# A change to a kernel

A Trainium2 kernel in raw Bass. Each change is traced through the code before it is run; then its result is given, and at the end why.

## The inputs

The reference program's inputs, by name, type and shape:

~~~text
x: float32 [8, 256, 256]
cond_256: float32 [8, 64]
L0_cond_Wq: float32 [256, 256]
L0_cond_Wk: float32 [256, 256]
L0_cond_Wv: float32 [256, 256]
L0_cond_Wo: float32 [256, 256]
L0_cond_g1w: float32 [256, 64]
L0_cond_g1b: float32 [256]
L0_cond_b1w: float32 [256, 64]
L0_cond_b1b: float32 [256]
L0_cond_g2w: float32 [256, 64]
L0_cond_g2b: float32 [256]
L0_cond_b2w: float32 [256, 64]
L0_cond_b2b: float32 [256]
L0_cond_gate_w: float32 [1024, 256]
L0_cond_hid_w: float32 [1024, 256]
L0_cond_out_w: float32 [256, 1024]
~~~

## The kernel

This version passes the check below. Parts that the changes do not touch are left out, as marked.

~~~python
from contextlib import ExitStack
import concourse.bass as bass
from concourse import mybir
F32 = mybir.dt.float32
F32R = mybir.dt.float32r
I32 = mybir.dt.int32
ALU = mybir.AluOpType
ACT = mybir.ActivationFunctionType
AX = mybir.AxisListType
P = 128
B, T, D = 8, 256, 256
HEADS, DH = 16, 16
HIDDEN = 1024
DT = 64
KT = D // P
TT = T // P
HT = HIDDEN // P
SLOTS = HEADS // 2
GROUPS = 4
CHUNKS = 8
EPS = 1e-6
QSCALE = 1.0 / 4.0
# ... lines 23 to 29 stand in the diff
NEWTON_STEPS = 3 + 4 * NEWTONS
class Step:
    def __init__(self, i, parity, looped):
        self.i, self.parity, self.looped = i, parity, looped
        inside = (lambda b: True) if looped else (lambda b: 0 <= b < B)
        self.a = i + 2 if inside(i + 2) else None
# ... lines 36 to 39 left out
        self.first = not looped and i == -2
    def at(self, i):
        return not self.looped and self.i == i
def steps(engine, emit):
    for i in range(-2, LOOP_FROM):
        emit(Step(i, i % 2, False))
    with engine.Fori(LOOP_FROM // 2, LOOP_TO // 2) as pair:
        for u in range(2):
            emit(Step(pair * 2 + u, u, True))
    for i in range(LOOP_TO, B + 2):
        emit(Step(i, i % 2, False))
F_START = 1
STORE_START = 16
def layer_kernel(nc, x_t, cond_t, cond_w, cond_b, w_attn, w_gate, w_hid, w_out, consts, score_rows, out_t):
    ctx = ExitStack()
    with ctx:
# ... lines 56 to 61 left out
        x_sb = sb("x_sb", [P, KT, B * T])
# ... lines 63 to 65 left out
        ident, rows_lo, rows_hi = const_sb[:, 0:P], const_sb[:, P:P + 1], const_sb[:, P + 1:P + 2]
# ... lines 67 to 80 left out
        norm_sq = norm_y = norm_x
        h_hi, h_lo = sb("h_hi", [P, 2, KT, T], F32R), sb("h_lo", [P, 2, KT, T], F32R)
        g_hi, g_lo = sb("g_hi", [P, KT, T], F32R), sb("g_lo", [P, KT, T], F32R)
        qk = sb("qk", [P, KT, 4, T], F32R)
        Q_HI, Q_LO, K_HI, K_LO = range(4)
        stack = [sb(f"stack{n}", [P, SLOTS, 2, T], F32R) for n in range(2)]
        v_aug = [sb(f"v_aug{n}", [P, TT, 2, SLOTS, 32]) for n in range(2)]
        m_raw = sb("m_raw", [P, TT, 2, SLOTS])
        m_split = sb("m_split", [P, TT, 2, 2, SLOTS], F32R)
        m_rows = sb("m_rows", [32, T])
        probs = sb("probs", [P, 2, 2, 2, T])
        on_hi, on_lo = sb("on_hi", [P, 2, T], F32R), sb("on_lo", [P, 2, T], F32R)
        s_pack = sb("s_pack", [P, 2, T])
        o_norm = s_pack
# ... lines 95 to 98 left out
        act_f, s_bcast, x1 = place(0, 0, 4), place(0, 4, 2), place(0, 6, 2)
        resid = raw[1][:, 0:4 * T].rearrange("p (b a t) -> p b a t", b=2, t=T)
        y_sb, o_pack = place(1, 4, 2), place(1, 6, 2)
        th, o_part, s_part = place(2, 0, 2), place(2, 2, 2), place(2, 4, 2)
        s_recip = s_part
        s_ps = pb("s_ps", [P, 2, 2, T])
        st_ps = pb("st_ps", [P, 2, 2, T])
        o_ps = pb("o_ps", [P, 2, 2, T])
        dense = [pb(f"dense{n}", [P, 2, T]) for n in range(2)]
        x_loaded = [sem(f"x_loaded{n}") for n in range(3)]
        cond_loaded, const_loaded, score_rows_loaded = sem("cond_loaded"), sem("const_loaded"), sem("score_rows_loaded")
# ... lines 110 to 114 left out
        squares = [sem(f"squares{n}") for n in range(2)]
# ... lines 116 to 122 left out
        norm_hi = [sem(f"norm_hi{n}") for n in range(2)]
        norm_lo = [sem(f"norm_lo{n}") for n in range(2)]
        q_done, k_done, v_done = sem("q_done"), sem("k_done"), sem("v_done")
        qk_hi_ready, qk_lo_ready, v_ready = sem("qk_hi_ready"), sem("qk_lo_ready"), sem("v_ready")
        stack_loaded = [sem(f"stack_loaded{n}") for n in range(GROUPS)]
        scores_done, maxed, m_hi_ready, m_split_ready = sem("scores_done"), sem("maxed"), sem("m_hi_ready"), sem("m_split_ready")
        m_turned, m_rows_ready, m_loaded = sem("m_turned"), sem("m_rows_ready"), sem("m_loaded")
        scores_t_done, exp_done, pv_done = sem("scores_t_done"), sem("exp_done"), sem("pv_done")
        o_parts_ready, o_packed, s_spread, s_inverted, o_normed = (
            sem("o_parts_ready"), sem("o_packed"), sem("s_spread"), sem("s_inverted"), sem("o_normed"))
        on_hi_ready, on_lo_ready = sem("on_hi_ready"), sem("on_lo_ready")
        wo_done, x1_ready, resid_ready = sem("wo_done"), sem("x1_ready"), sem("resid_ready")
        f1_done, tanh_ready, silu_ready, act_ready = sem("f1_done"), sem("tanh_ready"), sem("silu_ready"), sem("act_ready")
        act_hi_ready, act_lo_ready, f2_done, y_ready, y_stored = (
            sem("act_hi_ready"), sem("act_lo_ready"), sem("f2_done"), sem("y_ready"), sem("y_stored"))
# ... lines 138 to 143 left out
        def tokens(b):
            return bass.ds(b * T, T)
        def norm_buffer_free(engine, st, n):
            if n == 0 and (st.looped or st.a >= 2):
                engine.wait_ge(v_done, st.a - 1)
# ... lines 149 to 152 left out
        def _(sp):
            def load_x(n, lo, hi):
                sp.dma_start(x_sb[:, :, lo * T:hi * T], x_t[:, :, lo * T:hi * T]).then_inc(x_loaded[n], 16)
            load_x(0, 0, 1)
            for counts in (act_ready, act_hi_ready, act_lo_ready, y_ready):
                sp.sem_inc(counts, F_START)
            sp.sem_inc(y_stored, STORE_START)
# ... lines 160 to 170 left out
            def stack_group(st, g):
                if st.c is not None:
                    sp.wait_ge(scores_t_done, CHUNKS * st.c + 2 * g + 2)
                if st.first and g == 0:
                    sp.wait_ge(filled, FILLS)
                if g == 0:
                    sp.wait_ge(qk_lo_ready, 2 * (st.a + 1))
                dst = stack[st.parity]
                sp.dma_start(dst[3:P:4, 2 * g:2 * g + 2, 0, :].bitcast(F32), zero_rows[:, :].unsqueeze(1).broadcast_to([32, 2, T])).then_inc(stack_loaded[g], 16)
                for sl in range(2):
                    slot = 2 * g + sl
                    j = slot % 4
                    src = qk[32 * j:32 * j + 32, slot // 4, :, :].bitcast(F32)
                    for r, pair in enumerate((src[:, Q_HI:K_HI + 1:2, :], src[:, Q_LO:K_HI + 1, :], src[:, Q_HI:K_LO + 1:3, :])):
                        sp.dma_start(dst[r:P:4, slot, :, :].bitcast(F32), pair).then_inc(stack_loaded[g], 16)
            def emit(st):
# ... lines 187 to 189 left out
                if st.s is not None:
                    sp.wait_ge(m_rows_ready, st.s + 1)
                    sp.dma_start(stack[1 - st.parity][3:P:4, :, 0, :].bitcast(F32),
                                 m_rows[:, :].unsqueeze(1).broadcast_to([32, SLOTS, T])).then_inc(m_loaded, 16)
# ... lines 194 to 199 left out
                if st.f is not None:
                    sp.wait_ge(y_ready, F_START + st.f + 1)
                    sp.dma_start(out_t[:, :, tokens(st.f)], y_sb).then_inc(y_stored, 16)
            steps(sp, emit)
            sp.wait_ge(y_stored, STORE_START + 16 * B)
        @block.tensor
        def _(pe):
# ... lines 207 to 232 left out
            def stats(st, n, b):
                d = dense_bank(st, STAT1 if n == 0 else STAT2)
                pe.wait_ge(square_sums[n], b + 1)
                product(d[:, 0, :], [(mean_w[:, :], norm_sum[n][:, :])]).then_inc(stats_done[n], 1)
# ... lines 237 to 243 left out
            def values(st):
                d = dense_bank(st, VV)
                h = 1 - st.parity
                for t in range(TT):
                    tok = slice(t * P, t * P + P)
                    last = product(d[:, t, :], three(lambda k: h_hi[:, h, k, tok], lambda k: h_lo[:, h, k, tok],
                                                     lambda k: attn_hi[:, k, 2 * D:3 * D], lambda k: attn_lo[:, k, 2 * D:3 * D],
                                                     range(KT)))
                last.then_inc(v_done, 1)
            def scores(st, chunk):
                g, half = chunk // 2, chunk % 2
                if half == 0:
                    pe.wait_ge(stack_loaded[g], 16 * STACK_DMAS * (st.s + 1))
                pe.wait_ge(maxed, CHUNKS * st.s + chunk)
                buf = stack[1 - st.parity]
                for sl in range(2):
                    for par in range(2):
                        win = slice(64 * par, 64 * par + 64)
                        last = product(s_ps[:, par, sl, :], [(buf[win, 2 * g + sl, 0, half * P:half * P + P],
                                                              buf[win, 2 * g + sl, 1, :])])
                last.then_inc(scores_done, 1)
            def scores_t(st, chunk):
                g, half = chunk // 2, chunk % 2
                if chunk == 0:
                    pe.wait_ge(m_loaded, 16 * (st.c + 1))
                pe.wait_ge(exp_done, CHUNKS * st.c + chunk)
                buf = stack[st.parity]
                for sl in range(2):
                    for par in range(2):
                        win = slice(64 * par, 64 * par + 64)
                        last = product(st_ps[:, par, sl, :], [(buf[win, 2 * g + sl, 1, half * P:half * P + P],
                                                               buf[win, 2 * g + sl, 0, :])])
                last.then_inc(scores_t_done, 1)
            def probs_v(st, chunk):
                g, half = chunk // 2, chunk % 2
                if chunk == 0:
                    pe.wait_ge(v_ready, 2 * (st.c + 1))
                    pe.wait_ge(o_packed, 2 * st.c)
                pe.wait_ge(exp_done, CHUNKS * st.c + chunk + 1)
                for j in range(4):
                    last = nc.tensor.matmul(o_ps[32 * j:32 * j + 32, g // 2, g % 2, :],
                                            v_aug[st.parity][:, half, g % 2, 4 * (g // 2) + j, :],
                                            probs[:, chunk % 2, j % 2, j // 2, :], start=(half == 0), stop=(half == 1))
                last.then_inc(pv_done, 1)
            def max_rows(st):
                d = dense_bank(st, MT)
                pe.wait_ge(m_split_ready, st.s + 1)
                for t in range(TT):
                    lhs = m_split[:, t, :, :, :].rearrange("p a b s -> p (a b s)").bitcast(F32)
                    last = product(d[0:32, 0, t * P:t * P + P], [(lhs, ident)])
                last.then_inc(m_turned, 1)
            def out_proj(st):
                d = dense_bank(st, WO)
                pe.wait_ge(on_hi_ready, st.n + 1)
                pe.wait_ge(on_lo_ready, st.n + 1)
                for m in range(KT):
                    last = product(d[:, m, :], three(columns(attn_hi, 3 * D + m * P), columns(attn_lo, 3 * D + m * P),
                                                     lambda k: on_hi[:, k, :], lambda k: on_lo[:, k, :], range(2)))
                last.then_inc(wo_done, 1)
            def ffn_up(st, m, unit):
                d = dense_bank(st, unit)
                if m == 0:
                    pe.wait_ge(norm_hi[1], st.f + 1)
                    pe.wait_ge(norm_lo[1], st.f + 1)
                for half, (hi, lo) in enumerate(((gate_hi, gate_lo), (hid_hi, hid_lo))):
                    last = product(d[:, half, :], three(columns(hi, m * P), columns(lo, m * P),
                                                        lambda k: g_hi[:, k, :], lambda k: g_lo[:, k, :], range(KT)))
                last.then_inc(f1_done, 1)
            down = {}
            def ffn_down(st, part):
                if part == 0:
                    down["bank"] = dense_bank(st, F2)
                if part < 2:
                    pe.wait_ge(act_hi_ready, F_START + HT * st.f + 4 * (part + 1))
                    pe.wait_ge(act_lo_ready, F_START + HT * st.f + 4 * (part + 1))
# ... lines 319 to 324 left out
                if part == 3:
                    last.then_inc(f2_done, 1)
            pe.wait_ge(cond_loaded, 16 * 3)
            for n in range(4 * KT):
                last = product(s_ps[:, 0, 0, n * B:n * B + B], [(cw_sb[:, n // KT, (n % KT) * P:(n % KT) * P + P], ct_sb[:, :])])
            last.then_inc(gb_product, 1)
            pe.wait_ge(filled, FILLS)
            pe.wait_ge(const_loaded, 16)
            def emit(st):
                A, S, C, N, F = (b is not None for b in (st.a, st.s, st.c, st.n, st.f))
# ... lines 335 to 371 stand in the diff
                        pe.wait_ge(w_lo_done[ATTN], 1)
# ... lines 373 to 434 stand in the diff
            act.dma_start(ct_sb[:, :], cond_t).then_inc(cond_loaded, 16)
            act.dma_start(cw_sb[:, :, :], cond_w).then_inc(cond_loaded, 16)
            act.dma_start(cb_sb[:, :], cond_b).then_inc(cond_loaded, 16)
            act.dma_start(const_sb[:, :], consts).then_inc(const_loaded, 16)
            def split_hi(w):
                act.wait_ge(w_loaded[w], 16)
                nc.scalar.activation(w_hi_sb[w][:, :, :], raw_view(w), ACT.Copy).then_inc(w_hi_done[w], 1)
            def norm_round(st, n, b):
                dst = h_hi[:, st.parity, :, :] if n == 0 else g_hi[:, :, :]
                act.wait_ge(norm_ready[n], 2 * (b + 1))
                norm_buffer_free(act, st, n)
                nc.scalar.activation(dst, norm_y[n][:, :, :], ACT.Copy).then_inc(norm_hi[n], 1)
            def exps(st, chunk):
                act.wait_ge(scores_t_done, CHUNKS * st.c + chunk + 1)
                if chunk >= 2 or st.looped or st.c > 0:
                    act.wait_ge(pv_done, CHUNKS * st.c + chunk - 1)
                nc.scalar.activation(probs[:, chunk % 2, :, :, :], st_ps[:, :, :, :], ACT.Exp).then_inc(exp_done, 1)
            def tanh(st, m):
                act.wait_ge(f1_done, HT * st.f + m + 1)
                act.wait_ge(act_ready, F_START + HT * st.f + max(m - 1, 0))
                bank = dense[UP_UNITS[m] % 2]
                nc.scalar.activation(th[:, m % 2, :], bank[:, 0, :], ACT.Tanh, scale=0.5).then_inc(tanh_ready, 1)
# ... lines 457 to 481 stand in the diff
                    exps(st, 1)
# ... lines 483 to 545 stand in the diff
                    split_hi(HID)
                    split_hi(OUT)
            steps(act, emit)
        @block.vector
        def _(dve):
            def split_lo(w):
                dve.wait_ge(w_hi_done[w], 1)
                nc.vector.tensor_tensor(w_lo_sb[w][:, :, :], raw_view(w), w_hi_sb[w][:, :, :].bitcast(F32),
                                        ALU.subtract).then_inc(w_lo_done[w], 1)
            def stats_turn(st, n, b):
                bank = (STAT1 if n == 0 else STAT2) % 2
                dve.wait_ge(stats_done[n], b + 1)
                dve.wait_ge(newton_step[n], NEWTON_STEPS * b)
                nc.vector.transpose(norm_tr[n][:, :, :].rearrange("p a c -> p (a c)"), dense[bank][:, 0, :]) \
                    .then_inc(stats_turned[n], 1)
                dve.wait_ge(stats_turned[n], b + 1)
                nc.vector.tensor_scalar(newton[n][:, 3, :], norm_tr[n][:, :, 0], EPS, None, ALU.add).then_inc(newton_step[n], 1)
                dve.wait_ge(newton_step[n], NEWTON_STEPS * b + 1)
                nc.vector.tensor_scalar(newton[n][:, 0, :], newton[n][:, 3, :], -0.5, None, ALU.mult).then_inc(newton_step[n], 1)
                nc.vector.tensor_scalar(newton[n][:, 1, :].bitcast(I32), newton[n][:, 3, :].bitcast(I32), -0.5, RSQRT_MAGIC,
                                        ALU.mult, ALU.add).then_inc(newton_step[n], 1)
            def normalise(st, n, b):
# ... lines 568 to 572 left out
                dve.wait_ge(norm_hi[n], b)
                dve.wait_ge(norm_lo[n], b)
                src = x_sb[:, :, tokens(b)] if n == 0 else x1[:, :, :]
                nc.vector.tensor_tensor(norm_x[n][:, :, :], src, norm_inv[:, :].unsqueeze(1).broadcast_to([P, KT, T]),
                                        ALU.mult).then_inc(x_scaled[n], 1)
                dve.wait_ge(x_scaled[n], b + 1)
                for k in range(KT):
                    scale = gb[:, (2 * n) * KT + k, bass.ds(b, 1)]
                    shift = gb[:, (2 * n + 1) * KT + k, bass.ds(b, 1)]
                    nc.vector.tensor_scalar(norm_y[n][:, k, :], norm_x[n][:, k, :], scale, shift, ALU.mult, ALU.add) \
                        .then_inc(norm_ready[n], 1)
            def maxima(st, chunk):
                g, half = chunk // 2, chunk % 2
                dve.wait_ge(scores_done, CHUNKS * st.s + chunk + 1)
                nc.vector.tensor_reduce(m_raw[:, half, :, 2 * g:2 * g + 2], s_ps[:, :, :, :], AX.X, ALU.max).then_inc(maxed, 1)
            def gated(st, m):
                bank = UP_UNITS[m] % 2
                dve.wait_ge(tanh_ready, HT * st.f + m + 1)
                nc.vector.scalar_tensor_tensor(th[:, m % 2, :], th[:, m % 2, :], 1.0, dense[bank][:, 0, :], ALU.add, ALU.mult) \
                    .then_inc(silu_ready, 1)
                dve.wait_ge(silu_ready, HT * st.f + m + 1)
                dve.wait_ge(act_hi_ready, F_START + HT * st.f + max(m - 3, 0))
                dve.wait_ge(act_lo_ready, F_START + HT * st.f + max(m - 3, 0))
                nc.vector.tensor_tensor(act_f[:, m % 4, :], th[:, m % 2, :], dense[bank][:, 1, :], ALU.mult) \
                    .then_inc(act_ready, 1)
# ... lines 598 to 603 stand in the diff
            dve.wait_ge(cond_loaded, 16 * 3)
            nc.vector.tensor_tensor(gb[:, :, :], s_ps[:, 0, 0, 0:4 * KT * B].rearrange("p (a b) -> p a b", b=B),
                                    cb_sb[:, :].unsqueeze(2).broadcast_to([P, 4 * KT, B]), ALU.add).then_inc(gb_ready, 1)
            dve.wait_ge(gb_ready, 1)
            for n in range(3):
                dve.wait_ge(x_loaded[n], 16)
# ... lines 610 to 707 stand in the diff
                    split_lo(HID)
                    split_lo(OUT)
            steps(dve, emit)
        @block.gpsimd
        def _(pool):
            for n in range(2):
                nc.gpsimd.memset(v_aug[n][:, :, :, :, :], 1.0).then_inc(filled, 1)
# ... lines 715 to 718 left out
            def square_x(a):
                pool.wait_ge(norm_hi[0], a)
                pool.wait_ge(norm_lo[0], a)
                nc.gpsimd.tensor_tensor(norm_sq[0][:, :, :], x_sb[:, :, tokens(a)], x_sb[:, :, tokens(a)], ALU.mult) \
                    .then_inc(squares[0], 1)
                add_squares(0, a)
            def add_squares(n, b):
                pool.wait_ge(squares[n], b + 1)
                pool.wait_ge(stats_done[n], b)
                nc.gpsimd.tensor_tensor(norm_sum[n][:, :], norm_sq[n][:, 0, :], norm_sq[n][:, 1, :], ALU.add) \
                    .then_inc(square_sums[n], 1)
            def newtons(n, b):
                v_half, y, w = (newton[n][:, k, :] for k in range(3))
                step = 3
                for _ in range(NEWTONS):
                    for op in (lambda: nc.gpsimd.tensor_tensor(w, y, y, ALU.mult),
                               lambda: nc.gpsimd.tensor_tensor(w, w, v_half, ALU.mult),
                               lambda: nc.gpsimd.tensor_tensor(w, w, three_halves[:, :], ALU.add),
                               lambda: nc.gpsimd.tensor_tensor(y, y, w, ALU.mult)):
                        pool.wait_ge(newton_step[n], NEWTON_STEPS * b + step)
                        op().then_inc(newton_step[n], 1)
                        step += 1
            def norm_rest(st, n, b):
                hi, lo = (h_hi[:, st.parity], h_lo[:, st.parity]) if n == 0 else (g_hi, g_lo)
                pool.wait_ge(norm_hi[n], b + 1)
                norm_buffer_free(pool, st, n)
                nc.gpsimd.tensor_tensor(lo[:, :, :], norm_y[n][:, :, :], hi[:, :, :].bitcast(F32), ALU.subtract) \
                    .then_inc(norm_lo[n], 1)
            def act_rest(st, m):
# ... lines 748 to 753 stand in the diff
                    for w in range(4):
                        pool.wait_ge(w_lo_done[w], 1)
                if A:
                    square_x(st.a)
                    newtons(0, st.a)
# ... lines 759 to 789 stand in the diff
           L0_cond_g2w, L0_cond_g2b, L0_cond_b2w, L0_cond_b2b, L0_cond_gate_w, L0_cond_hid_w, L0_cond_out_w):
    import numpy as np
    import concourse.bacc as bacc
    from concourse.bass_utils import run_bass_kernel_spmd
    def contraction_major(w_t, tiles):
        return np.ascontiguousarray(w_t.reshape(tiles, P, -1).transpose(1, 0, 2))
    w = {k: np.asarray(v) for k, v in dict(q=L0_cond_Wq, k=L0_cond_Wk, v=L0_cond_Wv, o=L0_cond_Wo).items()}
    wv = w["v"].T.reshape(D, 2, 2, 4, DH).transpose(0, 2, 1, 3, 4).reshape(D, D)
    wo = w["o"].T.reshape(2, 2, 4, DH, D).transpose(0, 2, 1, 3, 4).reshape(D, D)
# ... lines 799 to 801 left out
    rows = np.arange(P) % 32 < DH
# ... lines 803 to 825 left out
~~~

## The check

Each version is built for the chip and then run in the instruction-level simulator with its race detector on. The run must end, and the outputs must be finite and agree with the reference within bounds. A version can fail by a data race, a semaphore race, a deadlock, NaN or inf, wrong values, a read of memory that it has not written, or a refusal by the build. The simulator fills memory that was never written with NaN and refuses most reads of bytes that still belong to an earlier tile.

## Change 1, to the kernel above

~~~diff
--- before.py
+++ after.py
@@ -23,7 +23,7 @@
 LOOP_FROM, LOOP_TO = 2, 6
 STACK_DMAS = 7
 RSQRT_MAGIC = float(0x5F3759DF)
-F1A, STAT1, F1B, F1C, F1D, QQ, KK, WO, F1E, F1F, VV, F1G, F1H, STAT2, MT, F2 = range(16)
+F1A, STAT1, F1B, F1C, F1D, VV, F1E, WO, QQ, KK, STAT2, F1F, F1G, F1H, MT, F2 = range(16)
 UP_UNITS = (F1A, F1B, F1C, F1D, F1E, F1F, F1G, F1H)
 FILLS = 5
 NEWTONS = 3
@@ -335,37 +335,50 @@
                 if st.at(1):
                     for w in (GATE, HID, OUT):
                         pe.wait_ge(w_lo_done[w], 1)
-                if C:
-                    scores_t(st, 0)
-                if F:
-                    ffn_up(st, 0, F1A)
-                if A:
-                    stats(st, 0, st.a)
                 if S:
                     if st.at(-1):
                         pe.wait_ge(gb_ready, 1)
                         pe.wait_ge(score_rows_loaded, 32)
                     scores(st, 0)
+                if F:
+                    ffn_up(st, 0, F1A)
+                if C:
+                    scores_t(st, 0)
+                if A:
+                    stats(st, 0, st.a)
+                if F:
+                    ffn_up(st, 1, F1B)
                 if C:
                     probs_v(st, 0)
-                if F:
-                    ffn_up(st, 1, F1B)
                 if S:
                     scores(st, 1)
                 if C:
                     scores_t(st, 1)
                 if F:
                     ffn_up(st, 2, F1C)
+                if C:
+                    probs_v(st, 1)
+                if F:
+                    ffn_up(st, 3, F1D)
                 if S:
                     scores(st, 2)
                 if C:
-                    probs_v(st, 1)
-                if F:
-                    ffn_up(st, 3, F1D)
-                if S:
+                    scores_t(st, 2)
+                if S:
+                    values(st)
                     scores(st, 3)
                 if C:
-                    scores_t(st, 2)
+                    probs_v(st, 2)
+                if F:
+                    ffn_up(st, 4, F1E)
+                if C:
+                    scores_t(st, 3)
+                if N:
+                    out_proj(st)
+                if S:
+                    scores(st, 4)
+                if C:
+                    probs_v(st, 3)
                 if A:
                     if st.first:
                         pe.wait_ge(w_hi_done[ATTN], 1)
@@ -373,62 +386,48 @@
                     pe.wait_ge(norm_hi[0], st.a + 1)
                     pe.wait_ge(norm_lo[0], st.a + 1)
                     project(st, QQ, 0, q_done)
-                if S:
-                    scores(st, 4)
-                if C:
-                    probs_v(st, 2)
+                if C:
+                    scores_t(st, 4)
                 if A:
                     project(st, KK, D, k_done)
                 if S:
                     scores(st, 5)
                 if C:
-                    scores_t(st, 3)
-                if N:
-                    out_proj(st)
+                    probs_v(st, 4)
+                if N:
+                    stats(st, 1, st.n)
+                if F:
+                    ffn_up(st, 5, F1F)
+                if C:
+                    scores_t(st, 5)
+                if F:
+                    ffn_up(st, 6, F1G)
                 if S:
                     scores(st, 6)
                 if C:
-                    probs_v(st, 3)
-                if F:
-                    ffn_up(st, 4, F1E)
+                    probs_v(st, 5)
+                if F:
+                    ffn_up(st, 7, F1H)
+                if C:
+                    scores_t(st, 6)
+                if F:
+                    ffn_down(st, 0)
                 if S:
                     scores(st, 7)
                 if C:
-                    scores_t(st, 4)
-                if F:
-                    ffn_up(st, 5, F1F)
-                if C:
-                    probs_v(st, 4)
-                if S:
-                    values(st)
-                if F:
-                    ffn_up(st, 6, F1G)
-                if C:
-                    scores_t(st, 5)
-                if F:
-                    ffn_up(st, 7, F1H)
-                if N:
-                    stats(st, 1, st.n)
-                if C:
-                    probs_v(st, 5)
+                    probs_v(st, 6)
+                if F:
+                    ffn_down(st, 1)
+                if C:
+                    scores_t(st, 7)
+                if F:
+                    ffn_down(st, 2)
                 if S:
                     max_rows(st)
-                if F:
-                    ffn_down(st, 0)
-                if C:
-                    scores_t(st, 6)
-                if F:
-                    ffn_down(st, 1)
-                if C:
-                    probs_v(st, 6)
-                if F:
-                    ffn_down(st, 2)
-                if C:
-                    scores_t(st, 7)
+                if C:
+                    probs_v(st, 7)
                 if F:
                     ffn_down(st, 3)
-                if C:
-                    probs_v(st, 7)
             steps(pe, emit)
         @block.scalar
         def _(act):
@@ -457,25 +456,52 @@
             def act_round(st, m):
                 act.wait_ge(act_ready, F_START + HT * st.f + m + 1)
                 nc.scalar.activation(act_hi[:, m, :], act_f[:, m % 4, :], ACT.Copy).then_inc(act_hi_ready, 1)
+            def o_parts(st):
+                act.wait_ge(pv_done, CHUNKS * (st.n + 1))
+                act.wait_ge(o_normed, 2 * st.n)
+                nc.scalar.activation(o_part[:, :, :], o_ps[:, :, 0, :], ACT.Identity, scale=rows_lo).then_inc(o_parts_ready, 1)
+                nc.scalar.activation(s_part[:, :, :], o_ps[:, :, 0, :], ACT.Identity, scale=rows_hi).then_inc(o_parts_ready, 1)
+            def q_round(st):
+                for g in range(GROUPS):
+                    act.wait_ge(stack_loaded[g], 16 * STACK_DMAS * st.a)
+                act.wait_ge(q_done, st.a + 1)
+                nc.scalar.activation(qk[:, :, Q_HI, :], dense[QQ % 2][:, :, :], ACT.Copy, scale=QSCALE).then_inc(qk_hi_ready, 1)
+            def k_round(st):
+                act.wait_ge(k_done, st.a + 1)
+                nc.scalar.activation(qk[:, :, K_HI, :], dense[KK % 2][:, :, :], ACT.Copy).then_inc(qk_hi_ready, 1)
+            def o_round(st):
+                act.wait_ge(o_normed, 2 * (st.n + 1))
+                act.wait_ge(wo_done, st.n)
+                nc.scalar.activation(on_hi[:, :, :], o_norm[:, :, :], ACT.Copy).then_inc(on_hi_ready, 1)
+            def square_x1(st):
+                act.wait_ge(x1_ready, st.n + 1)
+                act.wait_ge(norm_hi[1], st.n)
+                act.wait_ge(norm_lo[1], st.n)
+                nc.scalar.activation(norm_sq[1][:, :, :], x1[:, :, :], ACT.Square).then_inc(squares[1], 1)
+            def place_v(st):
+                act.wait_ge(v_done, st.s + 1)
+                if st.looped or st.s >= 2:
+                    act.wait_ge(pv_done, CHUNKS * (st.s - 1))
+                for e in range(2):
+                    src = dense[VV % 2][:, :, P * e:P * e + P].rearrange("p t (s d) -> p t s d", d=DH)
+                    dst = v_aug[1 - st.parity][:, :, e, :, DH * e:DH * e + DH]
+                    nc.scalar.activation(dst, src, ACT.Copy).then_inc(v_ready, 1)
             def emit(st):
                 A, S, C, N, F = (b is not None for b in (st.a, st.s, st.c, st.n, st.f))
                 if st.first:
                     split_hi(ATTN)
-                if st.first:
                     act.wait_ge(const_loaded, 16)
                     act.wait_ge(filled, FILLS)
                 if st.at(1):
                     for w in range(4):
                         act.wait_ge(w_lo_done[w], 1)
                 if N:
-                    act.wait_ge(pv_done, CHUNKS * (st.n + 1))
-                    act.wait_ge(o_normed, 2 * st.n)
-                    nc.scalar.activation(o_part[:, :, :], o_ps[:, :, 0, :], ACT.Identity, scale=rows_lo).then_inc(o_parts_ready, 1)
-                    nc.scalar.activation(s_part[:, :, :], o_ps[:, :, 0, :], ACT.Identity, scale=rows_hi).then_inc(o_parts_ready, 1)
+                    o_parts(st)
+                if F:
+                    tanh(st, 0)
                 if C:
                     exps(st, 0)
                 if F:
-                    tanh(st, 0)
                     tanh(st, 1)
                     act_round(st, 0)
                 if C:
@@ -483,63 +509,49 @@
                 if F:
                     tanh(st, 2)
                     act_round(st, 1)
-                if A:
-                    norm_round(st, 0, st.a)
-                if F:
                     tanh(st, 3)
                     act_round(st, 2)
                 if C:
                     exps(st, 2)
-                if A:
-                    for g in range(GROUPS):
-                        act.wait_ge(stack_loaded[g], 16 * STACK_DMAS * st.a)
-                    act.wait_ge(q_done, st.a + 1)
-                    nc.scalar.activation(qk[:, :, Q_HI, :], dense[QQ % 2][:, :, :], ACT.Copy, scale=QSCALE).then_inc(qk_hi_ready, 1)
-                    act.wait_ge(k_done, st.a + 1)
-                    nc.scalar.activation(qk[:, :, K_HI, :], dense[KK % 2][:, :, :], ACT.Copy).then_inc(qk_hi_ready, 1)
                 if F:
                     act_round(st, 3)
-                if N:
-                    act.wait_ge(o_normed, 2 * (st.n + 1))
-                    act.wait_ge(wo_done, st.n)
-                    nc.scalar.activation(on_hi[:, :, :], o_norm[:, :, :], ACT.Copy).then_inc(on_hi_ready, 1)
+                if S:
+                    place_v(st)
+                if A:
+                    norm_round(st, 0, st.a)
+                if N:
+                    o_round(st)
+                if F:
+                    tanh(st, 4)
                 if C:
                     exps(st, 3)
-                if N:
-                    act.wait_ge(x1_ready, st.n + 1)
-                    act.wait_ge(norm_hi[1], st.n)
-                    act.wait_ge(norm_lo[1], st.n)
-                    nc.scalar.activation(norm_sq[1][:, :, :], x1[:, :, :], ACT.Square).then_inc(squares[1], 1)
-                if F:
-                    tanh(st, 4)
+                if F:
+                    act_round(st, 4)
+                if N:
+                    square_x1(st)
+                if A:
+                    q_round(st)
                 if C:
                     exps(st, 4)
+                if A:
+                    k_round(st)
                 if F:
                     tanh(st, 5)
-                    act_round(st, 4)
-                if S:
-                    act.wait_ge(v_done, st.s + 1)
-                    if st.looped or st.s >= 2:
-                        act.wait_ge(pv_done, CHUNKS * (st.s - 1))
-                    for e in range(2):
-                        src = dense[VV % 2][:, :, P * e:P * e + P].rearrange("p t (s d) -> p t s d", d=DH)
-                        dst = v_aug[1 - st.parity][:, :, e, :, DH * e:DH * e + DH]
-                        nc.scalar.activation(dst, src, ACT.Copy).then_inc(v_ready, 1)
+                if C:
+                    exps(st, 5)
                 if F:
                     tanh(st, 6)
                     act_round(st, 5)
-                if C:
-                    exps(st, 5)
-                if F:
                     tanh(st, 7)
                     act_round(st, 6)
+                if C:
+                    exps(st, 6)
+                if F:
                     act_round(st, 7)
                 if C:
-                    exps(st, 6)
+                    exps(st, 7)
                 if N:
                     norm_round(st, 1, st.n)
-                if C:
-                    exps(st, 7)
                 if st.at(-1):
                     split_hi(GATE)
                 if st.at(0):
@@ -598,6 +610,54 @@
             def invert(st, pair):
                 dve.wait_ge(s_spread, st.n + 1)
                 nc.vector.reciprocal(s_recip[:, pair, :], s_bcast[:, pair, :]).then_inc(s_inverted, 1)
+            def pack(st):
+                dve.wait_ge(o_parts_ready, 2 * (st.n + 1))
+                dve.wait_ge(on_hi_ready, st.n)
+                dve.wait_ge(on_lo_ready, st.n)
+                nc.vector.scalar_tensor_tensor(o_pack[:, :, :], o_ps[:, :, 1, :], rows_hi, o_part[:, :, :],
+                                               ALU.mult, ALU.add).then_inc(o_packed, 1)
+                nc.vector.scalar_tensor_tensor(s_pack[:, :, :], o_ps[:, :, 1, :], rows_lo, s_part[:, :, :],
+                                               ALU.mult, ALU.add).then_inc(o_packed, 1)
+            def swap_sums(st):
+                dve.wait_ge(const_loaded, 16)
+                dve.wait_ge(o_packed, 2 * (st.n + 1))
+                nc.vector.stream_shuffle(s_bcast[:, :, :], s_pack[:, :, :], [(p + DH) % 32 for p in range(32)]) \
+                    .then_inc(s_spread, 1)
+            def divide(st):
+                for pair in range(2):
+                    dve.wait_ge(s_inverted, 2 * st.n + pair + 1)
+                    nc.vector.tensor_tensor(o_norm[:, pair, :], o_pack[:, pair, :], s_recip[:, pair, :], ALU.mult) \
+                        .then_inc(o_normed, 1)
+            def q_rest(st):
+                dve.wait_ge(qk_hi_ready, 2 * st.a + 1)
+                nc.vector.scalar_tensor_tensor(qk[:, :, Q_LO, :], dense[QQ % 2][:, :, :], QSCALE,
+                                               qk[:, :, Q_HI, :].bitcast(F32), ALU.mult, ALU.subtract).then_inc(qk_lo_ready, 1)
+            def k_rest(st):
+                dve.wait_ge(qk_hi_ready, 2 * st.a + 2)
+                nc.vector.tensor_tensor(qk[:, :, K_LO, :], dense[KK % 2][:, :, :], qk[:, :, K_HI, :].bitcast(F32),
+                                        ALU.subtract).then_inc(qk_lo_ready, 1)
+            def add_x(st):
+                dve.wait_ge(wo_done, st.n + 1)
+                dve.wait_ge(squares[1], st.n)
+                dve.wait_ge(resid_ready, st.n)
+                nc.vector.tensor_tensor(x1[:, :, :], dense[WO % 2][:, :, :], x_sb[:, :, tokens(st.n)], ALU.add).then_inc(x1_ready, 1)
+            def split_maxima(st):
+                dve.wait_ge(maxed, CHUNKS * (st.s + 1))
+                dve.wait_ge(m_turned, st.s)
+                nc.vector.tensor_copy(m_split[:, :, :, 0, :], m_raw[:, :, :, :]).then_inc(m_hi_ready, 1)
+                dve.wait_ge(m_hi_ready, st.s + 1)
+                nc.vector.tensor_tensor(m_split[:, :, :, 1, :], m_raw[:, :, :, :], m_split[:, :, :, 0, :].bitcast(F32),
+                                        ALU.subtract).then_inc(m_split_ready, 1)
+            def take_max_rows(st):
+                dve.wait_ge(m_turned, st.s + 1)
+                dve.wait_ge(m_loaded, 16 * st.s)
+                nc.vector.tensor_copy(m_rows[:, :], dense[MT % 2][0:32, 0, :]).then_inc(m_rows_ready, 1)
+            def result(st):
+                dve.wait_ge(f2_done, st.f + 1)
+                dve.wait_ge(resid_ready, st.f + 1)
+                dve.wait_ge(y_stored, STORE_START + 16 * st.f)
+                nc.vector.scalar_tensor_tensor(y_sb, dense[F2 % 2][:, :, :], 0.5, resid[:, st.parity, :, :],
+                                               ALU.mult, ALU.add).then_inc(y_ready, 1)
             nc.vector.memset(mean_w[:, :], 1.0 / D).then_inc(filled, 1)
             nc.vector.memset(zero_rows[:, :], 0.0).then_inc(filled, 1)
             dve.wait_ge(gb_product, 1)
@@ -610,98 +670,67 @@
             dve.wait_ge(const_loaded, 16)
             def emit(st):
                 A, S, C, N, F = (b is not None for b in (st.a, st.s, st.c, st.n, st.f))
+                if S:
+                    maxima(st, 0)
+                if N:
+                    pack(st)
+                if F:
+                    gated(st, 0)
+                if N:
+                    swap_sums(st)
+                if A:
+                    stats_turn(st, 0, st.a)
+                if N:
+                    invert(st, 0)
+                if F:
+                    gated(st, 1)
+                if S:
+                    maxima(st, 1)
+                if F:
+                    gated(st, 2)
+                if N:
+                    invert(st, 1)
+                if F:
+                    gated(st, 3)
+                if S:
+                    maxima(st, 2)
+                if N:
+                    divide(st)
+                if A:
+                    normalise(st, 0, st.a)
+                if S:
+                    maxima(st, 3)
+                if F:
+                    gated(st, 4)
+                if N:
+                    add_x(st)
+                if S:
+                    maxima(st, 4)
                 if st.first:
                     split_lo(ATTN)
-                if N:
-                    dve.wait_ge(o_parts_ready, 2 * (st.n + 1))
-                    dve.wait_ge(on_hi_ready, st.n)
-                    dve.wait_ge(on_lo_ready, st.n)
-                    nc.vector.scalar_tensor_tensor(o_pack[:, :, :], o_ps[:, :, 1, :], rows_hi, o_part[:, :, :],
-                                                   ALU.mult, ALU.add).then_inc(o_packed, 1)
-                    nc.vector.scalar_tensor_tensor(s_pack[:, :, :], o_ps[:, :, 1, :], rows_lo, s_part[:, :, :],
-                                                   ALU.mult, ALU.add).then_inc(o_packed, 1)
-                    dve.wait_ge(const_loaded, 16)
-                    dve.wait_ge(o_packed, 2 * (st.n + 1))
-                    nc.vector.stream_shuffle(s_bcast[:, :, :], s_pack[:, :, :], [(p + DH) % 32 for p in range(32)]) \
-                        .then_inc(s_spread, 1)
-                if F:
-                    gated(st, 0)
-                if A:
-                    stats_turn(st, 0, st.a)
-                if S:
-                    maxima(st, 0)
-                if N:
-                    invert(st, 0)
-                if F:
-                    gated(st, 1)
-                if S:
-                    maxima(st, 1)
-                if F:
-                    gated(st, 2)
-                if S:
-                    maxima(st, 2)
-                if A:
-                    normalise(st, 0, st.a)
-                if F:
-                    gated(st, 3)
-                if S:
-                    maxima(st, 3)
-                if N:
-                    invert(st, 1)
-                    for pair in range(2):
-                        dve.wait_ge(s_inverted, 2 * st.n + pair + 1)
-                        nc.vector.tensor_tensor(o_norm[:, pair, :], o_pack[:, pair, :], s_recip[:, pair, :], ALU.mult) \
-                            .then_inc(o_normed, 1)
-                if A:
-                    dve.wait_ge(qk_hi_ready, 2 * st.a + 1)
-                    nc.vector.scalar_tensor_tensor(qk[:, :, Q_LO, :], dense[QQ % 2][:, :, :], QSCALE,
-                                                   qk[:, :, Q_HI, :].bitcast(F32), ALU.mult, ALU.subtract) \
-                    .then_inc(qk_lo_ready, 1)
-                if S:
-                    maxima(st, 4)
-                if A:
-                    dve.wait_ge(qk_hi_ready, 2 * st.a + 2)
-                    nc.vector.tensor_tensor(qk[:, :, K_LO, :], dense[KK % 2][:, :, :], qk[:, :, K_HI, :].bitcast(F32),
-                                            ALU.subtract).then_inc(qk_lo_ready, 1)
+                if A:
+                    q_rest(st)
+                    k_rest(st)
                 if S:
                     maxima(st, 5)
-                    maxima(st, 6)
-                if N:
-                    dve.wait_ge(wo_done, st.n + 1)
-                    dve.wait_ge(squares[1], st.n)
-                    dve.wait_ge(resid_ready, st.n)
-                    nc.vector.tensor_tensor(x1[:, :, :], dense[WO % 2][:, :, :], x_sb[:, :, tokens(st.n)], ALU.add) \
-                    .then_inc(x1_ready, 1)
-                if F:
-                    gated(st, 4)
-                if S:
-                    maxima(st, 7)
-                    dve.wait_ge(maxed, CHUNKS * (st.s + 1))
-                    dve.wait_ge(m_turned, st.s)
-                    nc.vector.tensor_copy(m_split[:, :, :, 0, :], m_raw[:, :, :, :]).then_inc(m_hi_ready, 1)
-                    dve.wait_ge(m_hi_ready, st.s + 1)
-                    nc.vector.tensor_tensor(m_split[:, :, :, 1, :], m_raw[:, :, :, :], m_split[:, :, :, 0, :].bitcast(F32),
-                                            ALU.subtract).then_inc(m_split_ready, 1)
+                if N:
+                    stats_turn(st, 1, st.n)
                 if F:
                     gated(st, 5)
                     gated(st, 6)
+                if S:
+                    maxima(st, 6)
+                if F:
                     gated(st, 7)
-                if N:
-                    stats_turn(st, 1, st.n)
-                if S:
-                    dve.wait_ge(m_turned, st.s + 1)
-                    dve.wait_ge(m_loaded, 16 * st.s)
-                    nc.vector.tensor_copy(m_rows[:, :], dense[MT % 2][0:32, 0, :]) \
-                    .then_inc(m_rows_ready, 1)
+                if S:
+                    maxima(st, 7)
+                    split_maxima(st)
                 if N:
                     normalise(st, 1, st.n)
-                if F:
-                    dve.wait_ge(f2_done, st.f + 1)
-                    dve.wait_ge(resid_ready, st.f + 1)
-                    dve.wait_ge(y_stored, STORE_START + 16 * st.f)
-                    nc.vector.scalar_tensor_tensor(y_sb, dense[F2 % 2][:, :, :], 0.5,
-                                                   resid[:, st.parity, :, :], ALU.mult, ALU.add) \
-                    .then_inc(y_ready, 1)
+                if S:
+                    take_max_rows(st)
+                if F:
+                    result(st)
                 if st.at(-1):
                     split_lo(GATE)
                 if st.at(0):
@@ -748,6 +777,17 @@
                 pool.wait_ge(act_hi_ready, F_START + HT * st.f + m + 1)
                 nc.gpsimd.tensor_tensor(act_lo[:, m, :], act_f[:, m % 4, :], act_hi[:, m, :].bitcast(F32), ALU.subtract) \
                     .then_inc(act_lo_ready, 1)
+            def o_rest(st):
+                pool.wait_ge(on_hi_ready, st.n + 1)
+                pool.wait_ge(wo_done, st.n)
+                nc.gpsimd.tensor_tensor(on_lo[:, :, :], o_norm[:, :, :], on_hi[:, :, :].bitcast(F32), ALU.subtract) \
+                    .then_inc(on_lo_ready, 1)
+            def residual(st):
+                pool.wait_ge(x1_ready, st.n + 1)
+                if st.looped or st.n >= 2:
+                    pool.wait_ge(y_ready, F_START + st.n - 1)
+                nc.gpsimd.tensor_tensor(resid[:, 1 - st.parity, :, :], x1[:, :, :], x_sb[:, :, tokens(st.n)], ALU.add) \
+                    .then_inc(resid_ready, 1)
             def emit(st):
                 A, S, C, N, F = (b is not None for b in (st.a, st.s, st.c, st.n, st.f))
                 if st.at(1):
@@ -759,31 +799,25 @@
                 if F:
                     act_rest(st, 0)
                     act_rest(st, 1)
+                    act_rest(st, 2)
                 if A:
                     norm_rest(st, 0, st.a)
-                if F:
-                    act_rest(st, 2)
-                if N:
-                    pool.wait_ge(on_hi_ready, st.n + 1)
-                    pool.wait_ge(wo_done, st.n)
-                    nc.gpsimd.tensor_tensor(on_lo[:, :, :], o_norm[:, :, :], on_hi[:, :, :].bitcast(F32), ALU.subtract) \
-                        .then_inc(on_lo_ready, 1)
+                if N:
+                    o_rest(st)
                 if F:
                     act_rest(st, 3)
                 if N:
                     add_squares(1, st.n)
-                    pool.wait_ge(x1_ready, st.n + 1)
-                    if st.looped or st.n >= 2:
-                        pool.wait_ge(y_ready, F_START + st.n - 1)
-                    nc.gpsimd.tensor_tensor(resid[:, 1 - st.parity, :, :], x1[:, :, :], x_sb[:, :, tokens(st.n)], ALU.add) \
-                        .then_inc(resid_ready, 1)
                 if F:
                     act_rest(st, 4)
+                if N:
+                    residual(st)
+                    newtons(1, st.n)
+                if F:
                     act_rest(st, 5)
                     act_rest(st, 6)
                     act_rest(st, 7)
                 if N:
-                    newtons(1, st.n)
                     norm_rest(st, 1, st.n)
             steps(pool, emit)
 def kernel(x, cond_256, L0_cond_Wq, L0_cond_Wk, L0_cond_Wv, L0_cond_Wo, L0_cond_g1w, L0_cond_g1b, L0_cond_b1w, L0_cond_b1b,
~~~

### Trace

1. Hunks in order.
   - The unit enumeration is reordered: F1A 0, STAT1 1, F1B 2, F1C 3, F1D 4, VV 5, F1E 6, WO 7, QQ 8, KK 9, STAT2 10, F1F 11, F1G 12, F1H 13, MT 14, F2 15. `unit % 2` picks the dense PSUM bank.
   - The tensor `emit` is reordered: `scores(0)` first, `values` and `out_proj` earlier, `max_rows` after `ffn_down` part 2.
   - The scalar blocks become `o_parts`, `q_round`, `k_round`, `o_round`, `square_x1`, `place_v`, with a new order.
   - The vector blocks become `pack` through `result`; `split_lo(ATTN)` moves behind `normalise`.
   - The gpsimd blocks become `o_rest`, `residual`; `newtons(1)` moves before `act_rest(5)`.

2. Are waits lost in the refactoring? Scalar: `o_parts` keeps pv_done and o_normed, `q_round` keeps the four stack_loaded waits and q_done, `k_round` k_done, `o_round` o_normed and wo_done, `square_x1` x1_ready, norm_hi[1] and norm_lo[1], `place_v` v_done and the guarded pv_done. Vector: `pack`, `swap_sums`, `divide`, `q_rest`, `k_rest`, `add_x`, `split_maxima`, `take_max_rows` and `result` carry each removed wait. Gpsimd: `o_rest` and `residual` likewise. Operands are unchanged but for the dense PSUM bank that `unit % 2` picks, so no new engine or memory legality arises.

3. Does bank order match issue order? Bank 0 by number: F1A, F1B, F1D, F1E, QQ, STAT2, F1G, MT. The tensor queue issues them in that order. Bank 1: STAT1, F1C, VV, WO, KK, F1F, F1H, F2; again issue order. F2 (15) is now issued before MT (14), but they lie in different banks, and `down["bank"]` holds F2's bank over the later parts. The body of `dense_bank` is left out; its exact counts cannot be read. Readers follow the names (`dense[VV % 2]`, `UP_UNITS[m] % 2`).

4. The step indices are partly left out; parities (`stack[1 - st.parity]` for S, `resid[:, 1 - st.parity]` for N) fit s=i+1, c=i, n=i-1, f=i-2. First trip i=-2, only a=0: gpsimd squares, STAT1, `stats_turn`, `newtons`, `normalise`, then `split_lo(ATTN)`. Could QQ wait for a split that waits for QQ? QQ waits `w_lo_done[ATTN]`; the split waits `w_hi_done`, which scalar issues first of all, and `normalise` needs only STAT1, issued before QQ. `q_rest` is behind the split. No cycle. The x_loaded waits precede both old and new places of the split.

5. Trip i=-1 (a=1, s=0): `scores(0)` needs stack_loaded[0] ≥ 112, from the previous trip's 7 DMAs of 16. VV follows `scores(2)` and needs bank 1 free of STAT1, whose reader `stats_turn(0)` follows `maxima(0)`. Scalar blocks at `place_v` before `norm_round`; VV needs no new normalisation, since `h_hi[:, 1 - parity]` came from i=-2 and the tensor queue waited norm_hi[0] and norm_lo[0] there at QQ. That closes the moved read.

6. Middle trip, i=3, front half: `scores(0)` gives `maxima(0)`; `o_parts` has pv_done from the trip before; `pack` follows, so `probs_v(0)`'s o_packed wait is met. F1A, `tanh(0)`, `gated(0)` release F1B. STAT1 releases `stats_turn`, then F1C. `gated(1)` precedes `maxima(1)`, which `scores(2)` needs; F1B and `tanh(1)` precede both. VV waits for F1C's reader `gated(2)`, which stands before `invert(1)`. `scores(3)` needs `maxima(2)`, which stands behind `gated(3)`; F1D is issued before `scores(2)`. No blocked loop.

7. Does WO block too early? It needs on_hi and on_lo. `o_round` stands behind `place_v` and `norm_round(0)`; `divide` and `normalise` stand behind `maxima(2)`, whose scores are already issued. Gpsimd reaches `o_rest` after `act_rest(2)` and `norm_rest(0)`, and scalar's `act_round(2)` comes earlier. F1E, needed by `tanh(4)`, is before WO. WO runs; `add_x` then frees bank 1 for KK.

8. Back half: QQ needs bank 0 free of F1E, and `gated(4)` precedes `add_x`. Scalar goes `square_x1`, `q_round`, `exps(4)`, `k_round`; tensor goes QQ, `scores_t(4)`, KK. `k_rest` precedes `maxima(5)`, and `scores(5)` needs only `maxima(4)`. STAT2 needs `square_sums[1]`: `square_x1`, then `add_squares(1)` behind `act_rest(3)`. `stats_turn(1)` precedes `gated(5)`, and F1F is issued after STAT2. Gpsimd sits in `newtons(1)` with five act_rests done; `gated(7)` asks for act_lo at F_START+8f+4, so it is served. F2 part 0 waits for F1H's reader `gated(7)`; that stands behind `maxima(6)`, and `scores(6)` precedes F1H. Part 1 needs all act_lo, delivered after `newtons(1)`.

9. Tail: MT waits m_split_ready from `maxima(7)`; `scores(7)` comes before it. `normalise(1)` before `take_max_rows` needs only the newtons. On sync, `stack_group(3)` wants scores_t_done 8c+8; scores_t(7) is issued before MT, so either order of the left-out sync calls leaves the m_rows wait reachable.

10. Overwrites. First g_hi. `norm_round(1)` follows `tanh(7)`, which waited f1_done 8f+8; g_lo's writer waits that round's norm_hi[1]. act_hi of the next batch follows F1A's f1_done, and the Trainium skill states matmuls complete in program order, so the preceding F2 reads are finished.

11. m_raw: the next `maxima(0)` follows a `scores(0)` issued after MT, which waited m_split_ready. s_pack aliases o_norm: `pack` waits on_hi_ready and on_lo_ready n, and `divide` waits s_inverted behind s_spread. s_recip aliases s_part: `o_parts` waits o_normed 2n. v_aug: `place_v` waits pv_done 8(s-1), the reads of batch s-2.

12. Can next-generation stack increments disturb scores waits? Group g waits scores_t_done 8c+2g+2. `scores_t(1)` follows `scores(0)`, `scores_t(3)` follows `scores(2)`, `scores_t(5)` follows `scores(4)`, `scores_t(7)` follows `scores(6)`. At i=-1 no C exists, but `q_round` waited every group's full 112 before qk_lo_ready can rise.

13. Staging reuse: place() buffers sit in raw, also the weight staging. First writers come at i=1: scalar and gpsimd wait four w_lo_done there, and `pack` follows o_parts_ready. Last trips, i=8 (N=7, F=6) and i=9 (F=7), drop blocks only; the remaining sequence F1A…F2 keeps the order of step 3.

14. Weighing: no cycle and no unordered access appears in the printed lines. The riskiest access is the early `values` read of h and write of bank 1; the earlier norm_hi[0]/norm_lo[0] waits close the read, and the bank 1 order of step 3, with `dense_bank`, the write. The left-out body of `dense_bank` is the remaining doubt. A pass is forecast.

Verdict before the run: it passes the check (chance of passing: 87 in 100).

### Result

The version passed the check.

## Why change 1 passed

A near version deadlocked:

~~~text
DeadlockException: Deadlock detected!
simulate(): machine quiescent with 26 timeline(s) still parked — deadlock:
  core 0 I-2621: parked on SemWait { wait: SyncWait { sync_type: semaphore, id: 142, ant_name: Some("q_done"), wait_mode: sem_ge_imm, wait_value: Some(1), wait_reg: None }, receive_overhead_ns: 8 }
  core 0 I-3322: parked on SemWait { wait: SyncWait { sync_type: semaphore, id: 145, ant_name: Some("qk_hi_ready"), wait_mode: sem_ge_imm, wait_value: Some(1), wait_reg: None }, receive_overhead_ns: 7 }
[cut]
~~~

From that version to this one:

~~~diff
--- before.py
+++ after.py
@@ -707,4 +707,6 @@
                 if S:
                     maxima(st, 4)
+                if st.first:
+                    split_lo(ATTN)
                 if A:
                     q_rest(st)
@@ -730,6 +732,4 @@
                 if F:
                     result(st)
-                if st.first:
-                    split_lo(ATTN)
                 if st.at(-1):
                     split_lo(GATE)
~~~

The order could most easily have broken in the first trip, over the weight split for ATTN. The tensor queue, in `if st.first`, waits `w_hi_done[ATTN]` and, by the printed `pe.wait_ge(w_lo_done[ATTN], 1)`, the low part too, before `project(st, QQ, 0, q_done)`. Only `split_lo(ATTN)` on the vector queue raises `w_lo_done[ATTN]`. In this version it stands before `q_rest(st)`, behind `normalise(st, 0, st.a)`. Its own wait, `w_hi_done[w]`, is met by `split_hi(ATTN)`, first in the scalar `emit`, so QQ can run.

The near version issued `split_lo(ATTN)` after `result(st)`, so after `q_rest`. There `q_rest` waits `qk_hi_ready` for `2 * st.a + 1`, which is 1 at a=0; `q_round` waits `q_done` for 1; QQ waits for the split queued behind `q_rest`. That closes a cycle. The message fits: one timeline is parked on `q_done` at 1, likely scalar's `q_round`, and one on `qk_hi_ready` at 1, likely vector's `q_rest`. The tensor wait is not in the part shown. The deciding rule comes from the code: a wait holds everything queued behind it on that engine. The two versions differ only in the place of `split_lo(ATTN)`.

On a chip. No chip run of this version is shown, and a pass in the simulator leaves that open.

The trace in hindsight. The forecast was right. Step 4 decided it: it asked "Could QQ wait for a split that waits for QQ?" and closed it with "`q_rest` is behind the split", exactly the order the near version reverses. Step 3 holds: its list for bank 0 "F1A, F1B, F1D, F1E, QQ, STAT2, F1G, MT" is right by number, and the issue order also agrees, so nothing there falls. The doubt over the left-out body of `dense_bank` in steps 3 and 14 is settled by the run, for the simulator. Steps 4 and 9 rest partly on left-out lines: the step indices and the sync queue's calls.

To carry over. When one engine's blocks are reordered, check one-time work done only in the first trip: each split that another engine's product waits for must be queued before any wait on that product's results.
